# A change to a kernel

A Trainium2 kernel in raw Bass for eight cores. Each change is traced through the code before it is run; then its result is given, and at the end why.

## The inputs

From the reference program:

~~~python
kernel_name = 'mk_prb_d1_jaxref_1024_7b6613'
~~~

The reference program's inputs, by name, type and shape, before any split over the cores:

~~~text
L0_attn_x: float32 [16, 2048, 1024]
L0_attn_wq: float32 [1024, 1024]
L0_attn_wk: float32 [1024, 1024]
L0_attn_wv: float32 [1024, 1024]
L0_attn_wo: float32 [1024, 1024]
L0_attn_pope_bias: float32 [16, 64]
L0_ffn_cn_w1: float32 [1024, 1024]
L0_ffn_cn_b1: float32 [1024]
L0_ffn_cn_w2: float32 [1024, 512]
L0_ffn_cn_b2: float32 [512]
L0_ffn_cn_w3: float32 [512, 256]
L0_ffn_cn_b3: float32 [256]
L0_ffn_cn_w4: float32 [256, 1]
L0_ffn_cn_b4: float32 [1]
L0_ffn_gc_w1: float32 [1024, 512]
L0_ffn_gc_b1: float32 [512]
L0_ffn_gc_w2: float32 [512, 256]
L0_ffn_gc_b2: float32 [256]
L0_ffn_gc_w3: float32 [256, 1]
L0_ffn_gc_b3: float32 [1]
L0_ffn_adaptive_range: float32 [1]
~~~

## The kernel

This version passes the check below. Parts that the changes do not touch are left out, as marked.

~~~python
import numpy as np
import ml_dtypes
import concourse.bass as bass
import concourse.mybir as mybir
from concourse.bass_utils import run_bass_kernel_spmd
F32 = mybir.dt.float32
BF16 = mybir.dt.bfloat16
AF = mybir.ActivationFunctionType
ALU = mybir.AluOpType
AX = mybir.AxisListType
PI = float(np.pi)
S, BATCH, DM, NH = 2048, 2, 1024, 16
D = DM // NH
CK = DM // 128
NP = NH // 2
TB = S // 128
SQC = 1024
QT = 512
NCH = S // QT
C_B1, C_B2, C_B3, C_GB1, C_GB2, C_B4, C_GB3, C_AR, C_POPE, N_SM = 0, 8, 12, 14, 18, 20, 21, 22, 23, 31
class Order:
    def __init__(self):
        self.stages = []
        self.uses = {}
        self.counts = {}
        self.index = {}
        self.place = {}
        self.w = 0
    def add(self, kind, *key, bank=None):
        self.counts[kind] = self.counts.get(kind, 0) + 1
        self.index[(kind,) + key] = self.counts[kind]
        if bank:
            self.uses[bank] = self.uses.get(bank, 0) + 1
            self.place[(kind,) + key] = (bank, self.uses[bank])
        self.stages.append((kind, key))
    def wbank(self):
        self.w += 1
        return f"w{self.w % 2}"
    def nth(self, kind, *key):
        return self.index[(kind,) + key]
    def at(self, kind, *key):
        return self.place[(kind,) + key]
def order_of_work():
    o = Order()
    def qk_unit(s, j, w, ch):
        got = [("qk", s, j, w, ch, c) for c in range(CK)]
        got.append(("qexp", s, j, w, ch))
        got.append(("ln1p", s, j, w, ch))
        if ch % 2:
            got.append(("rope", s, j, w, ch // 2))
        return got
    def v_unit(s, half, tb):
        return [("v", s, half, tb, c) for c in range(CK)] + [("vev", s, half, tb)]
    def put(st):
        first = st[0] in ("qk", "v") and st[-1] == 0
        o.add(*st, bank=o.wbank() if first else None)
    def pv(s, n, later, now):
        j, i = n // 64, n % 64
        key = (s, j, i // 32, i // 16 % 2, i % 16)
        if i % 16 == 0:
            o.add("pvstart", *key[:4], bank="pv0")
            o.uses["pv1"] = o.uses.get("pv1", 0) + 1
        o.add("pv", *key)
        if i % 16 == 15:
            o.add("evac", *key[:4])
            for r in range(4):
                later.append((now + 2 + 2 * r, ("rcp",) + key[:4] + (r,)))
            later.append((now + 10, ("nmul",) + key[:4]))
    def attention(s):
        later = []
        for j in range(NP):
            fills = []
            if j + 1 < NP:
                for u in range(8):
                    fills += qk_unit(s, j + 1, u // 4, u % 4)
                    if j < 4 and u % 2:
                        fills += v_unit(s, 1, 4 * j + u // 2)
            k = 0
            while k < len(fills):
                if fills[k][0] == "ln1p":
                    tail = [fills.pop(k)]
                    if k < len(fills) and fills[k][0] == "rope":
                        tail.append(fills.pop(k))
                    k = min(k + 2, len(fills))
                    fills[k:k] = tail
                    k += len(tail)
                else:
                    k += 1
            side = {}
            if j == 0:
                side.setdefault(0, []).append(("ld_wv", s, 1))
            if j + 2 < NP:
                side.setdefault(0, []).append(("ld_wqk", s, j + 2))
            if j == 0:
                side.setdefault(0, []).append(("ones1", s))
            if j + 1 < NP:
                for r, i in enumerate((11, 13, 14, 28)):
                    side.setdefault(i, []).append(("ktab", s, j + 1, r))
            if j == 1:
                for c, i in enumerate((12, 15, 29, 31, 45, 47, 60, 62)):
                    side.setdefault(i, []).append(("gcsum", s, c))
            if s == 0 and 2 <= j < 6:
                for b in range(4):
                    tb = 4 * (j - 2) + b
                    side.setdefault(0 + 16 * b, []).append(("ldu", tb, 0))
                    side.setdefault(12 + 16 * b, []).append(("stat", 1, tb))
            if s == 0 and j == 6:
                side.setdefault(10, []).append(("rstd", 1))
            if j == NP - 1:
                side.setdefault(0, []).extend([("ld_w1", s), ("ld_wo", s), ("ld_gw1", s)])
                side.setdefault(40, []).append(("gc1", s))
            mm = [k for k, st in enumerate(fills) if st[0] in ("qk", "v")]
            total, given, pos = len(mm), 0, 0
            for i in range(64):
                n = j * 64 + i
                o.add("score", s, j, i // 32, i // 16 % 2, i % 16)
                ahead = 0
                while i % 16 == 2 and ahead < 4 and given < total and n > 2:
                    if fills[pos][0] in ("qk", "v"):
                        given += 1
                        ahead += 1
                    put(fills[pos])
                    pos += 1
                if n >= 2:
                    pv(s, n - 2, later, n)
                for st in side.get(i, ()):
                    if st[0] == "ldu":
                        o.add(*st, bank=f"u{st[1] % 2}")
                    elif st[0] == "gc1":
                        o.add(*st, bank=o.wbank())
                    else:
                        o.add(*st)
                due = [st for t, st in later if t <= n]
                later[:] = [(t, st) for t, st in later if t > n]
                for st in due:
                    o.add(*st)
                target = min(total, -(-total * (i + 1) // 60))
                while given < target or (pos < len(fills) and fills[pos][0] not in ("qk", "v")):
                    if fills[pos][0] in ("qk", "v"):
                        given += 1
                    put(fills[pos])
                    pos += 1
            while pos < len(fills):
                put(fills[pos])
                pos += 1
        for n in (NP * 64 - 2, NP * 64 - 1):
            pv(s, n, later, NP * 64)
        for _, st in later:
            o.add(*st)
    def lnorm(s, tb):
        o.add("lnorm", s, tb)
        o.add("lntr", s, tb, bank=f"s{tb % 2}")
    for s in range(BATCH):
        o.add("ld_wv", s, 0)
# ... lines 155 to 158 left out
        if s == 0:
            for tb in range(6):
                o.add("ldx0", tb, bank=f"l{tb % 6}")
            o.add("stat", 0, 0)
            o.add("stat", 0, 1)
            lnorm(0, 0)
            units = [(w, ch) for ch in range(NCH) for w in (1, 0)]
            late = []
            for t in range(TB):
                if t + 6 < TB:
                    o.add("ldx0", t + 6, bank=f"l{t % 6}")
                if t == 6:
                    o.add("ld_tabs", s)
                if t + 1 < TB:
                    lnorm(0, t + 1)
                if t == 9:
                    o.add("trig")
                    for r in range(4):
                        o.add("ktab", s, 0, r)
                if t >= 1:
                    for st in v_unit(s, 0, t - 1)[:-1]:
                        put(st)
                if t >= 2:
                    o.add("vev", s, 0, t - 2)
                if t + 2 < TB:
                    o.add("stat", 0, t + 2)
                if t in (10, 11, 12, 13):
                    w, half = t % 2, (t - 10) // 2
                    if half == 0:
                        for ch in range(2):
                            for st in qk_unit(s, 0, w, ch):
                                if st[0] == "rope":
                                    late.append(st)
                                else:
                                    put(st)
                if t in (12, 14):
                    o.add(*late.pop(0))
            for st in v_unit(s, 0, TB - 1)[:-1]:
                put(st)
            o.add("vev", s, 0, TB - 2)
            o.add("vev", s, 0, TB - 1)
            for w in (1, 0):
                for ch in (2, 3):
                    for st in qk_unit(s, 0, w, ch):
                        put(st)
            o.add("ld_wqk", s, 1)
            o.add("ld_small")
        else:
            o.add("ld_tabs", s)
            for r in range(4):
                o.add("ktab", s, 0, r)
            late = []
            for u in range(8):
                for st in qk_unit(s, 0, 1 - u // 4, u % 4):
                    if st[0] == "rope":
                        late.append(st)
                    else:
                        put(st)
                if u >= 2:
                    for st in v_unit(s, 0, u - 2):
                        put(st)
                if u % 2 == 0 and late:
                    o.add(*late.pop())
            for tb in range(6, TB):
                for st in v_unit(s, 0, tb):
                    put(st)
                if tb == 6:
                    o.add(*late.pop())
        attention(s)
        for b in range(2):
            o.add("ldx", s, b, bank=f"x{b}")
        if s == 0:
            o.add("ldu", 0, 1, bank="u0")
        o.add("negw", s)
        def unit(kind, q, ob):
            o.add(kind, s, q, ob, bank=o.wbank())
        due, ready = [], [0, 1]
        def flush(first=True):
            def fin1(tb):
                ready.remove(tb)
                o.add("fin1", s, tb)
                if tb + 2 < TB:
                    o.add("ldx", s, tb + 2, bank=f"x{tb % 2}")
            for tb in list(ready):
                if first and ("f4t", s, tb // 4, 2) in o.index:
                    fin1(tb)
            while due and ("fin1", s, due[0]) in o.index:
                tb = due.pop(0)
                o.add("fin2", s, tb)
                o.add("store", s, tb)
                if tb + 2 < TB:
                    ready.append(tb + 2)
        def fill(pool, n):
            for _ in range(min(n, len(pool))):
                kind, *key = pool.pop(0)
                if kind == "wo":
                    tb, h = key
                    while h == 0 and tb - 2 in due:
                        flush()
                    o.add("wo", s, tb, h, bank=f"s{tb % 2}" if h == 0 else None)
                    if h:
                        due.append(tb)
                else:
                    unit(kind, *key)
        def norm(tb):
            o.add("lnorm", 1, tb)
            if tb + 1 < TB:
                o.add("ldu", tb + 1, 1, bank="u0")
        def norm_out(tb, pool):
            if s:
                return
            if pool and pool[0][0] == "wo" and pool[0][2]:
                fill(pool, 1)
            flush()
            o.add("lntr", 1, tb, bank=f"s{tb % 2}")
        def outs(lo, hi):
            return [("wo", h // 2, h % 2) for h in range(2 * lo, 2 * hi)]
        def vu(kind, q, lo=0, hi=CK):
            return [(kind, q, ob) for ob in range(lo, hi)]
        for ob in range(CK):
            unit("u", 0, ob)
            if ob == 4:
                o.add("gca", s)
        def mixed(a, b):
            got = []
            while a or b:
                got += a[:2] + b[:2]
                a, b = a[2:], b[2:]
            return got
        fills = [vu("vv", 0) + vu("u", 1) + vu("vv", 1, 0, 4),
                 vu("vv", 1, 4) + mixed(outs(0, 4), vu("u", 2)) + vu("vv", 2, 0, 2),
                 vu("vv", 2, 2) + mixed(outs(4, 8), vu("u", 3)),
                 vu("vv", 3) + outs(8, 12) + (outs(12, 14) if s else [])]
        for q in range(NCH):
            pool = fills[q]
            extra = len(pool) - 20
            for it in range(3):
                for ob in range(4):
                    o.add("f2", s, q, it, ob, bank=o.wbank())
                if q == 0 and it == 0:
                    o.add("gc2", s, bank="pv1")
                    o.add("gcb", s)
                fill(pool, 1 if it else 2)
                flush()
                o.add("f3", s, q, it, 0, bank=o.wbank())
                fill(pool, 1 if it else 2)
                flush()
                if s == 0 and it:
                    norm_out(4 * q + 2 * it - 2, pool)
                    flush()
                    norm(4 * q + 2 * it - 1)
                o.add("f3", s, q, it, 1, bank=o.wbank())
                if q == 0 and it == 0:
                    o.add("gc3", s, bank="pv1")
                    o.add("gcc", s)
                fill(pool, 1)
                flush()
                if it < 2:
                    o.add("f4b", s, q, it, bank="pv0")
                o.add("f4t", s, q, it, bank="pv1")
                if it < 2:
                    for g in range(4):
                        fill(pool, 1)
                        o.add("mix", s, q, it + 1, g)
                    flush()
                    fill(pool, 1 + it + max(0, extra - it))
                    flush()
                    if s == 0:
                        if it:
                            norm_out(4 * q + 1, pool)
                        flush()
                        norm(4 * q + 2 * it)
                else:
                    fill(pool, len(pool))
                    norm_out(4 * q + 3, pool)
                    flush(q == 3)
        for tb in range(14 if s else 12, TB):
            fill(outs(tb, tb + 1), 2)
            flush()
    return o
def build_program():
    nc = bass.Bass("TRN2", target_bir_lowering=False)
    def inp(name, shape):
        return nc.dram_tensor(name, shape, F32, kind="ExternalInput").ap()
    x_d = inp("x", [BATCH, S, DM])
    wqk_d = inp("wqk", [NP, 128, 2 * CK * 128])
    wv_d = inp("wv", [2, 128, CK * 512])
    wo_d = inp("wo", [128, CK * DM])
    w1_d, w2_d, w3_d = inp("cnw1", [128, CK * DM]), inp("cnw2", [128, CK * 512]), inp("cnw3", [128, 4 * 256])
    w4_d = inp("cnw4", [128, 2 * 128])
    g1_d, g2_d, g3_d = inp("gcw1", [128, CK * 512]), inp("gcw2", [128, 4 * 256]), inp("gcw3", [128, 2 * 128])
    sm_d = inp("small", [128, N_SM])
    out_d = nc.dram_tensor("out", [BATCH, S, DM], F32, kind="ExternalOutput").ap()
    inv = 10000.0 ** (-(np.arange(D, dtype=np.float64) / D))
    fr = np.arange(S, dtype=np.float64)[None, :] * inv[:, None]
    cs, sn = np.cos(fr), np.sin(fr)
    tc_d = nc.inline_tensor(np.concatenate([cs, cs], 0).astype(ml_dtypes.bfloat16), "cosc").ap()
    ts_d = nc.inline_tensor(np.concatenate([sn, sn], 0).astype(ml_dtypes.bfloat16), "sinc").ap()
    ident_d = nc.inline_tensor(np.eye(128, dtype=ml_dtypes.bfloat16), "identc").ap()
    A = nc.alloc_sbuf_tensor
    sm, ident = A("sm", [128, N_SM], F32), A("ident", [128, 128], BF16)
    w3t, gw2t = A("w3t", [128, 4 * 256], BF16), A("gw2t", [128, 4 * 256], BF16)
    w4r, gw3r = A("w4r", [128, 256], BF16), A("gw3r", [128, 256], BF16)
    epsc = A("epsc", [128, 3], F32)
    ang, negb, cosb, sinb, msinb = [A(n, [128, NP], F32) for n in ("ang", "negb", "cosb", "sinb", "msinb")]
    bst = [A(f"bst{i}", [128, 12], F32) for i in range(2)]
    mv = A("mv", [128, BATCH * TB * 2], F32)
    rs = A("rs", [128, BATCH * TB], F32)
    gcv, hgp, hg1, hg2 = A("gcv", [128, CK], F32), A("hgp", [128, 4], F32), A("hg1", [128, 4], BF16), A("hg2", [128, 2], BF16)
    tgf, cA, cB, gtmp = A("tgf", [128, 1], F32), A("cA", [128, 1], F32), A("cB", [128, 1], F32), A("gtmp", [128, 2], F32)
    cb = [A(f"cb{p}", [128, QT], BF16) for p in range(2)]
    tzt = [A(f"tzt{p}", [128, 4], F32) for p in range(2)]
    ct = [[A(f"ct{p}_{it}", [128, 4], F32) for it in range(3)] for p in range(2)]
    cf = [[A(f"cf{p}_{n}", [128, 4], F32) for n in ("m", "al", "be", "m1", "m2", "s", "br", "nbr", "mr", "k1", "k2")] for p in range(2)]
    regions = {}
    top = 0
    for name, size in (("xn", 32), ("ai", 16), ("v0", 24), ("v1", 24), ("qk", 32), ("tab", 24), ("w", 16), ("pt", 6), ("pvs", 8), ("u", 8), ("ex", 8)):
        regions[name] = top
        top += size * 1024
    base, _ = nc.bump_sbuf(top)
    def R(name, region, at, width, dtype):
        return nc.alloc_sbuf_tensor_at(name, [128, width], dtype, offset=base + regions[region] + at)
    K = 1024
    xn = R("xn", "xn", 0, CK * S, BF16)
    ai = [R(f"ai{j}", "ai" if j < 4 else "v0", (j % 4) * 4 * K, S, BF16) for j in range(NP)]
    V = [R("V0", "v0", 0, TB * 768, BF16), R("V1", "v1", 0, TB * 768, BF16)]
    lx = [R(f"lx{i}", "v1", i * 4 * K, DM, F32) for i in range(6)]
    xt = [R(f"xt{i}", "v1", i * 8 * K, DM, F32) for i in range(2)]
    yt = [R(f"yt{i}", "v1", i * 8 * K + 4 * K, DM, F32) for i in range(2)]
    nw1 = R("nw1", "v1", 16 * K, 4 * DM, BF16)
    qe = [[R(f"qe{p}_{h}", "qk", p * 16 * K + h * 4 * K, S, BF16) for h in range(2)] for p in range(2)]
    ke = [[R(f"ke{p}_{h}", "qk", p * 16 * K + 8 * K + h * 4 * K, S, BF16) for h in range(2)] for p in range(2)]
    gw1 = R("gw1", "qk", 0, CK * 512, F32)
    h1 = [R("h1A", "v0", 16 * K, CK * QT, BF16), R("h1B", "qk", 0, CK * QT, BF16)]
    h2, h3 = R("h2", "qk", 8 * K, 4 * QT, BF16), R("h3", "qk", 12 * K, 2 * QT, BF16)
    tz = R("tz", "qk", 14 * K, QT, F32)
    ut_ = [R("ua", "qk", 16 * K, CK * QT, BF16), R("ub", "pvs", 0, CK * QT, BF16)]
    vt_ = [R("va", "qk", 24 * K, CK * QT, BF16), R("vb", "ex", 0, CK * QT, BF16)]
    mx = [R("mx0", "pt", 4 * K, 2 * QT, BF16), R("mx1", "u", 4 * K, 2 * QT, BF16)]
    alb = R("alb", "u", 6 * K, QT, BF16)
    Tc, Ts = R("Tc", "tab", 0, S, BF16), R("Ts", "tab", 4 * K, S, BF16)
    TcK, TsK = R("TcK", "tab", 8 * K, S, BF16), R("TsK", "tab", 12 * K, S, BF16)
    mag = [R(f"mag{i}", "tab", (16 + 2 * i) * K, 1024, BF16) for i in range(2)]
    etmp = R("etmp", "tab", 20 * K, 1024, F32)
    woT = R("woT", "tab", 0, CK * DM, BF16)
    w2t = R("w2t", "tab", 16 * K, CK * 512, BF16)
    wqk = [R(f"wqk{i}", "w", i * 4 * K, 2 * CK * 128, BF16) for i in range(2)]
    wvt = R("wvt", "w", 8 * K, CK * 512, BF16)
    w1t = R("w1t", "w", 0, CK * DM, BF16)
    pt = [R(f"pt{i}", "pt", i * 2 * K, SQC, BF16) for i in range(3)]
    xnb = [R(f"xnb{i}", "pt", i * 2 * K, DM, BF16) for i in range(2)]
    stg, rec = R("stg", "pvs", 0, SQC, F32), R("rec", "pvs", 4 * K, SQC, F32)
    ut = [R(f"ut{i}", "u", i * 4 * K, DM, F32) for i in range(2)]
    ps_s = [nc.alloc_psum_tensor(f"ps_s{i}", [128, 1024], F32) for i in range(2)]
    ps_pv = [nc.alloc_psum_tensor(f"ps_pv{i}", [128, 512], F32) for i in range(2)]
    ps_w = [nc.alloc_psum_tensor(f"ps_w{i}", [128, 512], F32) for i in range(2)]
    o = order_of_work()
    nth, at = o.nth, o.at
    LAST = TB * 4 * NP
# ... lines 418 to 424 left out
    sem = {n: nc.alloc_semaphore(n) for n in names}
    def pw(bank):
        return ps_w[int(bank[1])]
    def pe_program(pe):
        def free(bank, n):
            if n > 1:
                pe.wait_ge(sem[f"{bank}_free"], n - 1)
        pe.wait_ge(sem["ident_ld"], 16)
        for kind, key in o.stages:
            if kind == "lntr":
                s, tb = key
                bank, n = at(kind, *key)
                pe.wait_ge(sem["lnorm_done"], nth("lnorm", s, tb))
                free(bank, n)
                dst = ps_s[tb % 2].bitcast(BF16)
# ... lines 440 to 442 left out
            elif kind == "v":
                s, half, tb, c = key
                bank, n = at("v", s, half, tb, 0)
                if c == 0:
                    if tb == 0:
                        pe.wait_ge(sem["wv_ld"], 16 * nth("ld_wv", s, half))
                    if half == 0:
                        b, k = at("lntr", s, tb)
                        pe.wait_ge(sem[f"{b}_free"], k)
                    free(bank, n)
# ... lines 453 to 456 left out
            elif kind == "qk":
                s, j, w, ch, c = key
                bank, n = at("qk", s, j, w, ch, 0)
                if c == 0:
                    pe.wait_ge(sem[f"wqk_ld{j % 2}"], 16 * (s * 4 + j // 2 + 1))
                    if j == 0:
                        for tb in (4 * ch + 2, 4 * ch + 3):
                            b, k = at("lntr", s, tb)
                            pe.wait_ge(sem[f"{b}_free"], k)
                    free(bank, n)
# ... lines 467 to 470 left out
            elif kind == "score":
                s, j, hh, sq, blk = key
                n = nth("score", *key)
                if hh == 0 and sq == 0 and blk == 0:
                    pe.wait_ge(sem["rope_done"], max(nth("rope", s, j, w, 1) for w in range(2)))
                    if j == 0:
                        for b in range(2):
# ... lines 478 to 485 left out
            elif kind == "pv":
                s, j, hh, sq, blk = key
                n = nth("pv", *key)
                pe.wait_ge(sem["exp_done"], n)
                if blk == 0 and hh == 0 and sq == 0 and j % 4 == 0:
                    pe.wait_ge(sem["ones_done"], 2 * s + 1 + j // 4)
                if hh == 0 and sq == 0 and j in (0, 4):
                    b, k = v_bank[(s, j // 4, blk)]
                    pe.wait_ge(sem[f"{b}_free"], k)
                _, use = at("pvstart", s, j, hh, sq)
                at_v = blk * 768 + j % 4 * 192 + hh * 64
                for m in range(2):
                    if blk == 0:
                        free(f"pv{m}", use if m == 0 else use + pv1_off[s])
                    mm = pe.matmul(ps_pv[m][:], V[j // 4][:, at_v:at_v + 128], pt[(n - 1) % 3][:, m * 512:(m + 1) * 512],
                                   start=(blk == 0), stop=(blk == TB - 1))
                    if blk == TB - 1 and m == 0:
                        mm.then_inc(sem["pv0_full"], 1)
                if blk == TB - 1:
# ... lines 505 to 529 left out
            elif kind == "gc3":
# ... lines 531 to 535 left out
                mm.then_inc(sem["pv1_full"], 1)
            elif kind in ("u", "vv"):
                s, q, ob = key
                bank, n = at(kind, *key)
                if q == 0 and ob == 0:
                    pe.wait_ge(sem["w1_ld"], 16 * (s + 1)) if kind == "u" else pe.wait_ge(sem["negw_done"], s + 1)
                free(bank, n)
                for k in range(CK):
                    t = k if kind == "u" else (k + 4) % CK
                    if kind == "vv" and 2 <= t < 6:
                        lhs = nw1[:, (t - 2) * DM + ob * 128:(t - 2) * DM + (ob + 1) * 128]
                    else:
# ... lines 548 to 550 left out
            elif kind == "f2":
                s, q, it, ob = key
                bank, n = at(kind, *key)
                if ob == 0 and q == 0 and it == 0:
                    pe.wait_ge(sem["w2_ld"], 16 * (s + 1))
                free(bank, n)
                for k in range(CK):
                    if ob == 0 and it and k in (0, 4, 6):
                        pe.wait_ge(sem["mixg_done"], 2 * nth("mix", s, q, it, max(1, k // 2)))
                    if ob == 0 and it == 0 and k in (0, CK - 1):
                        for kk in ((CK - 3, CK - 2) if k == 0 else (k,)):
                            hb, hn = at("u", s, q, kk)
# ... lines 563 to 578 left out
            elif kind in ("f4b", "f4t"):
# ... lines 580 to 593 left out
                mm.then_inc(sem[f"{bank}_full"], 1)
            elif kind == "wo":
                s, tb, h = key
                bank, n = at("wo", s, tb, 0)
                if h == 0:
                    if tb == 0:
# ... lines 600 to 608 left out
    for kind, key in o.stages:
        if (kind,) + key in o.place:
            b, n = at(kind, *key)
            gone[b] = n
            if kind == "v":
                v_bank[key[:3]] = (b, n)
        if kind == "score" and key[1:] == (0, 0, 0, 0):
            s_used[(kind,) + key] = (gone["s0"], gone["s1"])
        if kind == "pvstart" and key[1:] == (0, 0, 0):
            pv1_off[key[0]] = gone.get("pv1", 0) + 1 - gone["pv0"]
    def act_program(act):
# ... lines 620 to 625 left out
        for kind, key in o.stages:
            if kind == "stat" and key[0] == 0 or kind == "rstd":
                if kind == "stat":
                    s, tb = key
                    lo, hi, need = tb, tb + 1, nth("stat", s, tb)
                else:
                    lo, hi, need = TB, 2 * TB, nth("stat", 1, TB - 1)
                act.wait_ge(sem["mv_done"], need)
                act.activation(rs[:, lo:hi], mv[:, 2 * lo + 1:2 * hi:2], AF.Ln, bias=epsc[:, 0:1], scale=1.0).then_inc(sem["rln_done"], 1)
                n_rln += 1
                act.wait_ge(sem["rln_done"], n_rln)
                act.activation(rs[:, lo:hi], rs[:, lo:hi], AF.Exp, bias=0.0, scale=-0.5).then_inc(sem["rs_done"], 1)
            elif kind == "lntr":
                s, tb = key
                bank, n = at(kind, *key)
# ... lines 641 to 689 left out
            elif kind == "u":
# ... lines 691 to 694 left out
                act.copy(ut_[q % 2][:, ob * QT:(ob + 1) * QT], pw(bank)[:]).then_inc(sem[f"{bank}_free"], 1)
            elif kind == "vv":
                s, q, ob = key
                bank, n = at(kind, *key)
# ... lines 699 to 722 left out
            elif kind == "f4t":
# ... lines 724 to 728 left out
                act.activation(tzt[q % 2][:], ps_pv[1][:, 0:4], AF.Tanh, bias=gtmp2[:], scale=0.5).then_inc(sem["pv1_free"], 1)
            elif kind == "fin1":
                s, tb = key
                q, b, i = tb // 4, tb % 4, tb % 2
                n = nth(kind, *key)
                sc, k1, k2 = [cf[q % 2][k][:, b:b + 1] for k in (5, 9, 10)]
                act.wait_ge(sem["coef_done"], s * NCH + q + 1)
                act.wait_ge(sem[f"x{i}_ld"], 16 * at("ldx", s, tb)[1])
                if at("ldx", s, tb)[1] > 1:
                    act.wait_ge(sem[f"out{i}_st"], 16 * (at("ldx", s, tb)[1] - 1))
                act.activation(yt[i][:, 0:256], xt[i][:, 0:256], AF.Identity, bias=k1, scale=sc)
                act.activation(yt[i][:, 256:768], xt[i][:, 256:768], AF.Identity, bias=k2, scale=sc)
# ... lines 741 to 743 left out
    for kind, key in o.stages:
        if kind == "pvstart":
            pv1_uses.append(at(kind, *key)[1] + pv1_off[key[0]])
    mix_steps = {}
    for kind, key in o.stages:
        if kind == "mix":
            mix_steps[key] = nth(kind, *key)
    def prev_chunk(s, q):
        return (s, q - 1) if q else (s - 1, NCH - 1)
    def dve_program(v):
        v.memset(epsc[:, 0:1], 1e-5)
# ... lines 755 to 757 left out
        v.wait_ge(sem["small_ld"], 16)
        v.tensor_scalar(ang[:], sm[:, C_POPE:C_POPE + NP], 0.0, -2 * PI, ALU.min, ALU.max).then_inc(sem["ang_done"], 1)
        v.wait_ge(sem["ang_done"], 2)
        v.tensor_scalar(gtmp[:, 0:1], sm[:, C_GB3:C_GB3 + 1], 0.5, None, ALU.mult)
# ... lines 762 to 764 left out
        for kind, key in o.stages:
# ... lines 766 to 771 left out
            elif kind == "ktab":
# ... lines 773 to 776 left out
                if r == 0:
                    if j == 0:
                        v.wait_ge(sem["tabs_ld"], 32 * (s + 1))
                    else:
                        v.wait_ge(sem["rope_done"], max(nth("rope", s, j - 1, w, 1) for w in range(2)))
                    v.tensor_scalar(TcK[:], Ts[:], msinb[:, j:j + 1], None, ALU.mult).then_inc(sem["ktab_done"], 1)
                elif r == 1:
# ... lines 784 to 790 left out
            elif kind == "stat":
                s, tb = key
                n = nth(kind, *key)
                src = ut[tb % 2] if s else lx[tb % 6]
                b, k = at("ldu", tb, 0) if s else at("ldx0", tb)
                v.wait_ge(sem[f"{b}_ld"], 16 * k)
                if n > 2:
# ... lines 798 to 801 left out
                v.bn_aggr(mv[:, 2 * (s * TB + tb):2 * (s * TB + tb) + 2], bst[n % 2][:]).then_inc(sem["mv_done"], 1)
            elif kind == "lnorm":
                s, tb = key
                n = nth(kind, *key)
# ... lines 806 to 809 left out
                if s:
                    b, c = at("ldu", tb, 1)
                    v.wait_ge(sem[f"{b}_ld"], 16 * c)
                if n > 2:
                    ps, ptb = divmod(n - 3, TB)
                    b, c = at("lntr", ps, ptb)
                    v.wait_ge(sem[f"{b}_full"], c)
                v.tensor_scalar(xnb[tb % 2][:], src[:], mv[:, 2 * k:2 * k + 1], rs[:, k:k + 1], ALU.subtract, ALU.mult).then_inc(sem["lnorm_done"], 1)
# ... lines 818 to 823 left out
            elif kind == "rope":
# ... lines 825 to 830 left out
                dst = (ke if w else qe)[j % 2]
                c0 = half * 1024
                for hh in range(2):
                    lo = hh * 64
                    v.tensor_mul(dst[hh][0:64, c0:c0 + 1024], mag[n % 2][lo:lo + 64, :], cs_[lo:lo + 64, c0:c0 + 1024])
                    op = v.tensor_mul(dst[hh][64:128, c0:c0 + 1024], mag[n % 2][lo:lo + 64, :], sn_[lo:lo + 64, c0:c0 + 1024])
                op.then_inc(sem["rope_done"], 1)
            elif kind == "evac":
# ... lines 839 to 847 left out
            elif kind == "rcp":
                s, j, hh, sq, r = key
                _, use = at("pvstart", s, j, hh, sq)
                v.wait_ge(sem["pv0_free"], use) if r < 2 else v.wait_ge(sem["pv1_free"], use + pv1_off[s])
                lo, hi = hh * 64, 64 - hh * 64
                v.reciprocal(rec[lo:lo + 64, r * 256:(r + 1) * 256], stg[hi:hi + 64, r * 256:(r + 1) * 256]).then_inc(sem["rcp_done"], 1)
            elif kind == "nmul":
                s, j, hh, sq = key
                n = nth(kind, *key)
                lo = hh * 64
                for m in range(2):
                    v.wait_ge(sem["rcp_done"], 4 * n - 2 + 2 * m)
                    v.tensor_mul(ai[j][lo:lo + 64, sq * SQC + m * 512:sq * SQC + (m + 1) * 512], stg[lo:lo + 64, m * 512:(m + 1) * 512],
                                 rec[lo:lo + 64, m * 512:(m + 1) * 512]).then_inc(sem["nmul_done"], 1)
            elif kind == "gcsum":
                s, c = key
                for tb in (TB - 2, TB - 1):
                    b, k = at("lntr", s, tb)
                    v.wait_ge(sem[f"{b}_free"], k)
                v.reduce_sum(gcv[:, c:c + 1], xn[:, c * S:(c + 1) * S], axis=AX.X).then_inc(sem["gcsum_done"], 1)
# ... lines 868 to 897 left out
            elif kind == "f4t":
# ... lines 899 to 903 left out
                if it == 2:
                    m, al, be, m1, m2, sc, br, nbr, mr, k1, k2 = cf[q % 2]
                    c1, c2, c3 = ct[q % 2]
                    b0 = s * TB + 4 * q
                    rq, mq = rs[:, b0:b0 + 4], mv[:, 2 * b0:2 * b0 + 8:2]
                    if s * NCH + q >= 2:
                        v.wait_ge(sem["twist_done"], 4 * (s * NCH + q - 1))
                    v.wait_ge(sem["ct_done"], k)
                    def step(op):
                        op.then_inc(sem["coef_step"], 1)
                    e = 11 * (s * NCH + q)
                    step(v.tensor_mul(m[:], c1[:], c2[:]))
                    step(v.tensor_add(be[:], c1[:], c2[:]))
                    step(v.tensor_mul(mr[:], mq, rq))
                    v.wait_ge(sem["coef_step"], e + 2)
                    step(v.tensor_scalar(al[:], m[:], -1.0, 1.0, ALU.mult, ALU.add))
                    step(v.tensor_mul(m1[:], c3[:], be[:]))
                    v.wait_ge(sem["coef_step"], e + 4)
                    step(v.tensor_mul(m2[:], c3[:], al[:]))
                    v.wait_ge(sem["coef_step"], e + 6)
                    step(v.tensor_sub(al[:], al[:], m1[:]))
                    step(v.tensor_add(be[:], be[:], m2[:]))
                    v.wait_ge(sem["coef_step"], e + 8)
# ... lines 927 to 940 left out
            elif kind == "mix":
# ... lines 942 to 951 left out
                if it == 1:
                    for ob in (2 * g, 2 * g + 1):
                        b, k = at("vv", s, q, ob)
                        v.wait_ge(sem[f"{b}_free"], k)
                    c_ = cb[0][:].unsqueeze(1).broadcast_to([128, 2, QT])
                    m2 = mx[g % 2][:].rearrange("p (a t) -> p a t", a=2)
                    if nth("mix", s, q, 1, 0) > 1 or g >= 2:
                        k = nth("mix", s, q, 1, g - 2) if g >= 2 else nth("mix", *prev_chunk(s, q), 1, g + 2)
                        v.wait_ge(sem["mixg_done"], 2 * k)
# ... lines 961 to 963 left out
                else:
# ... lines 965 to 971 left out
                    v.tensor_add(u2, u2, v2).then_inc(sem["mix_done"], 1)
            elif kind == "fin1":
                s, tb = key
                q, b, i = tb // 4, tb % 4, tb % 2
# ... lines 976 to 982 left out
            elif kind == "fin2":
                s, tb = key
                i = tb % 2
                bank, k = at("wo", s, tb, 0)
                v.wait_ge(sem["twist_done"], nth("fin1", s, tb))
                v.wait_ge(sem[f"{bank}_full"], k)
                v.tensor_add(yt[i][:], ps_s[tb % 2][:], yt[i][:]).then_inc(sem[f"{bank}_free"], 1)
    def pool_program(pool):
        for kind, key in o.stages:
            if kind == "ld_wv":
# ... lines 993 to 996 left out
                elif s:
                    b, n = at("vv", s - 1, NCH - 1, CK - 1)
                    pool.wait_ge(sem[f"{b}_full"], n)
                pool.dma_start(wvt[:], wv_d[half]).then_inc(sem["wv_ld"], 16)
            elif kind == "ld_wqk":
# ... lines 1002 to 1006 left out
                elif s:
                    b, n = at("vv", s - 1, NCH - 1, CK - 1)
                    pool.wait_ge(sem[f"{b}_full"], n)
                pool.dma_start(wqk[j % 2][:], wqk_d[j]).then_inc(sem[f"wqk_ld{j % 2}"], 16)
            elif kind == "vones":
                (s,) = key
                if s:
                    b, n = at("wo", s - 1, TB - 1, 0)
                    pool.wait_ge(sem[f"{b}_full"], n)
                pool.memset(V[0][:].rearrange("p (b x d) -> p b x d", x=3, d=64)[:, :, 1, :], 1.0).then_inc(sem["ones_done"], 1)
# ... lines 1017 to 1021 left out
            elif kind == "ones1":
# ... lines 1023 to 1025 left out
                else:
                    for i in range(2):
                        pool.wait_ge(sem[f"out{i}_st"], 16 * at("ldx", s - 1, TB - 2 + i)[1])
                pool.memset(V[1][:].rearrange("p (b x d) -> p b x d", x=3, d=64)[:, :, 1, :], 1.0).then_inc(sem["ones_done"], 1)
            elif kind == "ld_w1":
# ... lines 1031 to 1039 left out
    def sp_program(sp):
        for kind, key in o.stages:
# ... lines 1042 to 1050 left out
            elif kind == "ld_tabs":
                (s,) = key
                if s:
                    b, n = at("wo", s - 1, TB - 1, 0)
                    sp.wait_ge(sem[f"{b}_full"], n)
                sp.dma_start(Tc[:], tc_d).then_inc(sem["tabs_ld"], 16)
                sp.dma_start(Ts[:], ts_d).then_inc(sem["tabs_ld"], 16)
            elif kind == "ldu":
                tb, again = key
                b, n = at(kind, *key)
                if again:
                    if tb:
                        sp.wait_ge(sem["lnorm_done"], nth("lnorm", 1, tb - 1))
                    else:
                        sp.wait_ge(sem["mv_done"], nth("stat", 1, TB - 1))
# ... lines 1066 to 1068 left out
            elif kind == "ld_gw1":
                (s,) = key
                sp.wait_ge(sem["score_full"], nth("score", s, NP - 2, 1, 1, TB - 1))
                sp.dma_start(gw1[:], g1_d).then_inc(sem["gw1_ld"], 16)
            elif kind == "ldx":
                s, tb = key
                b, n = at(kind, *key)
                if tb < 2:
                    sp.wait_ge(sem["pv1_full"], pv1_uses[4 * NP * (s + 1) - 1])
                else:
                    sp.wait_ge(sem["twist_done"], nth("fin1", s, tb - 2))
                sp.dma_start(xt[tb % 2][:], x_d[s, tb * 128:(tb + 1) * 128, :]).then_inc(sem[f"{b}_ld"], 16)
            elif kind == "store":
                s, tb = key
                b, n = at("wo", s, tb, 0)
                sp.wait_ge(sem[f"{b}_free"], n)
                sp.dma_start(out_d[s, tb * 128:(tb + 1) * 128, :], yt[tb % 2][:]).then_inc(sem[f"out{tb % 2}_st"], 16)
        for i in range(2):
            sp.wait_ge(sem[f"out{i}_st"], 16 * o.uses[f"x{i}"])
    with nc.Block() as block:
# ... lines 1089 to 1092 left out
        block.sync(sp_program)
    return nc
_NC_CACHE = {}
def _get_nc(S, BATCH):
    key = (S, BATCH)
    if key not in _NC_CACHE:
        _NC_CACHE[key] = build_program()
    return _NC_CACHE[key]
def kernel(L0_attn_x, L0_attn_wq, L0_attn_wk, L0_attn_wv, L0_attn_wo, L0_attn_pope_bias,
           L0_ffn_cn_w1, L0_ffn_cn_b1, L0_ffn_cn_w2, L0_ffn_cn_b2, L0_ffn_cn_w3, L0_ffn_cn_b3,
# ... lines 1103 to 1109 left out
    def f32(a):
        return np.ascontiguousarray(np.asarray(a, np.float32))
    def rows(w):
        w = f32(w)
        return f32(w.reshape(w.shape[0] // 128, 128, w.shape[1]).transpose(1, 0, 2).reshape(128, -1))
    def cols(b):
        return f32(b).reshape(-1, 128).T
    wq, wk, wv, wo = f32(L0_attn_wq), f32(L0_attn_wk), f32(L0_attn_wv), f32(L0_attn_wo)
    pairs = [w.reshape(8, 128, 8, 128).transpose(0, 3, 2, 1) for w in (wq, wk)]
    wqk = f32(np.stack(pairs, 2).reshape(8, 128, 2048))
    wvT = f32(wv.reshape(2, 512, 8, 128).transpose(0, 3, 2, 1).reshape(2, 128, 4096))
    woT = f32(wo.reshape(1024, 8, 128).transpose(2, 1, 0).reshape(128, 8192))
    w4 = f32(L0_ffn_cn_w4).reshape(2, 128).T
    g3 = f32(L0_ffn_gc_w3).reshape(2, 128).T
# ... lines 1124 to 1128 left out
    shared = {
        "wqk": wqk, "wv": wvT, "wo": woT,
        "cnw1": rows(L0_ffn_cn_w1), "cnw2": rows(L0_ffn_cn_w2), "cnw3": rows(L0_ffn_cn_w3),
        "cnw4": f32(np.repeat(w4[:, :, None], 128, 2).reshape(128, 256)),
# ... lines 1133 to 1137 left out
    for c in range(n_cores):
        im = dict(shared)
        im["x"] = np.ascontiguousarray(x[c * bpc:(c + 1) * bpc])
        in_maps.append(im)
    res = run_bass_kernel_spmd(nc, in_maps, core_ids=list(range(n_cores)))
    return np.concatenate([r["out"] for r in res.results], axis=0)
~~~

## The check

Each version is built for the chip and then run in the instruction-level simulator with its race detector on. The run must end, and the outputs must be finite and agree with the reference within bounds. A version can fail by a data race, a semaphore race, a deadlock, NaN or inf, wrong values, a read of memory that it has not written, or a refusal by the build. The simulator fills memory that was never written with NaN and refuses most reads of bytes that still belong to an earlier tile.

## Change 1, to the kernel above

~~~diff
--- before.py
+++ after.py
@@ -234,23 +234,20 @@
             o.add(kind, s, q, ob, bank=o.wbank())
         due, ready = [], [0, 1]
         def flush(first=True):
-            def fin1(tb):
-                ready.remove(tb)
-                o.add("fin1", s, tb)
-                if tb + 2 < TB:
-                    o.add("ldx", s, tb + 2, bank=f"x{tb % 2}")
             for tb in list(ready):
                 if first and ("f4t", s, tb // 4, 2) in o.index:
-                    fin1(tb)
+                    ready.remove(tb)
+                    o.add("fin1", s, tb)
+                    if tb + 2 < TB:
+                        o.add("ldx", s, tb + 2, bank=f"x{tb % 2}")
             while due and ("fin1", s, due[0]) in o.index:
                 tb = due.pop(0)
                 o.add("fin2", s, tb)
                 o.add("store", s, tb)
-                if tb + 2 < TB:
-                    ready.append(tb + 2)
-        def fill(pool, n):
-            for _ in range(min(n, len(pool))):
-                kind, *key = pool.pop(0)
+                if 1 <= tb < TB - 1:
+                    ready.append(tb + 1)
+        def fill(units):
+            for kind, *key in units:
                 if kind == "wo":
                     tb, h = key
                     while h == 0 and tb - 2 in due:
@@ -261,79 +258,77 @@
                 else:
                     unit(kind, *key)
         def norm(tb):
-            o.add("lnorm", 1, tb)
-            if tb + 1 < TB:
-                o.add("ldu", tb + 1, 1, bank="u0")
-        def norm_out(tb, pool):
-            if s:
-                return
-            if pool and pool[0][0] == "wo" and pool[0][2]:
-                fill(pool, 1)
-            flush()
-            o.add("lntr", 1, tb, bank=f"s{tb % 2}")
-        def outs(lo, hi):
-            return [("wo", h // 2, h % 2) for h in range(2 * lo, 2 * hi)]
+            if s == 0:
+                o.add("lnorm", 1, tb)
+                if tb + 1 < TB:
+                    o.add("ldu", tb + 1, 1, bank="u0")
+        def norm_out(tb):
+            if s == 0:
+                o.add("lntr", 1, tb, bank=f"s{tb % 2}")
+        def wo(tb):
+            return [("wo", tb, 0), ("wo", tb, 1)]
         def vu(kind, q, lo=0, hi=CK):
             return [(kind, q, ob) for ob in range(lo, hi)]
         for ob in range(CK):
             unit("u", 0, ob)
             if ob == 4:
                 o.add("gca", s)
-        def mixed(a, b):
-            got = []
-            while a or b:
-                got += a[:2] + b[:2]
-                a, b = a[2:], b[2:]
-            return got
-        fills = [vu("vv", 0) + vu("u", 1) + vu("vv", 1, 0, 4),
-                 vu("vv", 1, 4) + mixed(outs(0, 4), vu("u", 2)) + vu("vv", 2, 0, 2),
-                 vu("vv", 2, 2) + mixed(outs(4, 8), vu("u", 3)),
-                 vu("vv", 3) + outs(8, 12) + (outs(12, 14) if s else [])]
         for q in range(NCH):
-            pool = fills[q]
-            extra = len(pool) - 20
+            pool = [vu("vv", 0) + vu("u", 1) + vu("vv", 1, 0, 4), vu("vv", 1, 4) + vu("u", 2) + vu("vv", 2, 0, 2),
+                    vu("vv", 2, 2) + vu("u", 3), vu("vv", 3)][q]
+            def take(n):
+                got, pool[:] = pool[:n], pool[n:]
+                return got
+            b = 4 * q - 4
+            a0, b0, c0, m0 = take(2), take(2), take(1), take(4)
+            if q == 0:
+                e0, a1, b1, c1, m1, e1, a2, b2 = take(2), take(1), take(1), take(1), take(4), take(2), [], []
+            elif q < 3:
+                e0, a1, b1, c1, m1, e1, a2, b2 = wo(b), wo(b + 1)[:1], wo(b + 1)[1:], take(1), take(4), wo(b + 2), wo(b + 3)[:1], wo(b + 3)[1:]
+            elif s:
+                e0, a1, b1, c1, m1, e1, a2, b2 = wo(b), wo(b + 1)[:1], wo(b + 1)[1:], [], wo(b + 2) + wo(b + 3), wo(b + 4), wo(b + 5)[:1], wo(b + 5)[1:]
+            else:
+                e0, a1, b1, c1, m1, e1, a2, b2 = wo(b), wo(b + 1)[:1], wo(b + 1)[1:], [], wo(b + 2), [], wo(b + 3)[:1], wo(b + 3)[1:]
+            phases = ((a0, b0, c0, m0, e0), (a1, b1, c1, m1, e1), (a2, b2, take(len(pool)), [], []))
             for it in range(3):
+                fa, fb, fc, fm, fe = phases[it]
                 for ob in range(4):
                     o.add("f2", s, q, it, ob, bank=o.wbank())
                 if q == 0 and it == 0:
                     o.add("gc2", s, bank="pv1")
                     o.add("gcb", s)
-                fill(pool, 1 if it else 2)
+                fill(fa)
                 flush()
                 o.add("f3", s, q, it, 0, bank=o.wbank())
-                fill(pool, 1 if it else 2)
-                flush()
-                if s == 0 and it:
-                    norm_out(4 * q + 2 * it - 2, pool)
-                    flush()
+                fill(fb)
+                if it:
+                    norm_out(4 * q + 2 * it - 2)
                     norm(4 * q + 2 * it - 1)
                 o.add("f3", s, q, it, 1, bank=o.wbank())
                 if q == 0 and it == 0:
                     o.add("gc3", s, bank="pv1")
                     o.add("gcc", s)
-                fill(pool, 1)
+                fill(fc)
                 flush()
                 if it < 2:
                     o.add("f4b", s, q, it, bank="pv0")
                 o.add("f4t", s, q, it, bank="pv1")
                 if it < 2:
                     for g in range(4):
-                        fill(pool, 1)
+                        fill(fm[g:g + 1])
                         o.add("mix", s, q, it + 1, g)
+                    fill(fe)
+                    if it:
+                        norm_out(4 * q + 1)
                     flush()
-                    fill(pool, 1 + it + max(0, extra - it))
-                    flush()
-                    if s == 0:
-                        if it:
-                            norm_out(4 * q + 1, pool)
-                        flush()
-                        norm(4 * q + 2 * it)
+                    norm(4 * q + 2 * it)
                 else:
-                    fill(pool, len(pool))
-                    norm_out(4 * q + 3, pool)
+                    norm_out(4 * q + 3)
                     flush(q == 3)
         for tb in range(14 if s else 12, TB):
-            fill(outs(tb, tb + 1), 2)
+            fill(wo(tb))
+            flush()
+        while due or ready:
             flush()
     return o
 def build_program():
~~~

### Trace

1. Hunks in order.
 - `flush`: `fin1` is inlined; after `fin2(tb)`, `ready` now receives `tb + 1` when `1 <= tb < TB - 1`, instead of `tb + 2`. Touches xt/yt, `x*_ld`, `out*_st`, `twist_done`, banks s0/s1.
 - `fill` takes a list. `norm` and `norm_out` carry the `s == 0` guard, and `norm_out` loses its leading flush and its completion of a half-issued wo.
 - `outs`, `mixed` and `fills` become per-chunk lists a0..b2; this moves u, vv (w0/w1) and wo (s0/s1).
 - The loop calls `fill(fa..fe)` with fewer flushes; the tail gains `while due or ready`.

2. Python level: do the unpackings match? Each branch gives eight values for `e0, a1, b1, c1, m1, e1, a2, b2`. `phases[it]` has five lists each. `outs` and `mixed` have no remaining printed caller. `fm[g:g+1]` on a short list yields an empty list, so the call is harmless.

3. Is every unit emitted exactly once? Chunk 0 has 20 entries: 2+2+1+4, then 2+1+1+1+4+2, total 20. Chunk 1 has 4+8+2=14: nine in it 0, then 1+4. Chunk 2 has 6+8=14, the same. Chunk 3 has 8: 2+2+1, and `take(4)` returns the last 3. The wo tiles are 0-3 in chunk 1, 4-7 in chunk 2, 8-11 in chunk 3 (8-13 when s=1), and the tail loop gives 12-15 or 14-15. Every `at` and `nth` lookup on these has an entry.

4. Are vv units placed before the mix that waits for them (`at("vv", s, q, ob)`)? Mix it=1, group g needs vv 2g and 2g+1.
 - Chunk 0: vv0-4 come before the mixes, vv5 before g=0, vv6 before g=1, vv7 before g=2.
 - Chunk 1: vv4-7 are in a0 and b0.
 - Chunk 2: vv2-6 come early, vv7 before g=0.
 - Chunk 3: vv5, 6, 7 come before g=0, 1, 2.
 All are ahead of need, so DVE waits on nothing later in the order.

5. f2 of chunk q waits at k=0 on the banks of u5 and u6, then on u7 at k=7. Could u5 and u6 now share a bank? Chunk 0 emits u1_5 (c1), then u1_6 and u1_7 (m1) with no w-bank unit between. Chunk 1 emits u2_5, 6, 7 likewise. Chunk 2 emits u3_3 (c1), then u3_4..7. `wbank` alternates, so u5 and u6 differ and the coverage holds. All eight u of q+1 precede its f2.

6. Does the new `ready` rule starve or loop for ever? Start `[0, 1]`. The first flush of chunk 1 places fin1(0), fin1(1), ldx(2), ldx(3). wo(0) then fin2(0): nothing is appended. wo(1) then fin2(1): appends 2. Then wo(2), fin1(2), fin2(2), append 3. Last: fin2(14) appends 15, and fin2(15) appends nothing. So tiles 2..15 each enter once, and `ready` and `due` both empty.

7. The inner loop `while h == 0 and tb - 2 in due: flush()` could spin if fin1(tb-2) is blocked on f4t. Worst case is s=1, chunk 3. After c1, fin2(9) is placed and ready=[10]. m1 emits wo(10), wo(11), giving due [10, 11]. wo(12,0) finds 10 in due: flush places fin1(10), fin2(10), and the loop ends. After wo(12), a flush places fin1(11), fin2(11). wo(13,0) finds 11 gone. due=[12,13] waits until `flush(q == 3)` after f4t(1,3,2), which places fin1(12), fin2(12). Tail: wo(14,0) needs 12 gone, true; its flush places fin1(13), fin2(13). wo(15,0) needs 13 gone, true; its flush places fin1(14), fin2(14). The final while places fin1(15), fin2(15). No spin.

8. The removed flush in `norm_out` is the sharpest suspicion: PE at lntr calls `free(bank, n)`, so the previous wo in that bank needs fin2 ahead of anything depending on lntr. For s=0, chunk 1:
 - lntr(4), s0: previous wo(0), with fin2(0) placed in the flush closing it 0.
 - lntr(5), s1: wo(1), whose fin2 comes from the flush after c1.
 - lntr(6), s0: wo(2), fin2 from the flush closing it 1.
 - lntr(7), s1: wo(3), fin2 from the flush after fc in it 2.
 Chunk 2 repeats this with wo(4..7) and lntr(8..11). Chunk 3: lntr(12) follows fin2(8), lntr(13) fin2(9), lntr(14) fin2(10), lntr(15) fin2(11). The order has no such cycle.

9. Could lntr land between the two halves of one wo in its bank? wo(1,0) and wo(1,1) are on s1; norm_out(4), on s0, comes after both. wo(3), wo(9) and wo(11) behave alike, and wo(10) is split only by a mix. No half is overwritten, and the bank use counts stay in step with the full increments.

10. yt and xt reuse: ACT fin1(tb) waits `out{i}_st` for all earlier stores of parity i. store(tb-2) precedes fin1(tb), because fin1(tb) now follows fin2(tb-1). ldx(tb+2) waits `twist_done` for fin1(tb). The new rule only delays fin1. At s=1, ldx(1,0) is use 9 and the wait is 128, eight earlier stores, all placed.

11. xnb reuse: lnorm(1,tb) waits the `lntr(1,tb-2)` full count; for example lnorm(6) follows lntr(4). ldu(tb+1) waits lnorm(tb). The placement per iteration is that of the earlier version.

12. cf reuse: f4t(q,2) waits `twist_done` at 4*(s*NCH+q-1). For s=0, q=2 that is 4, and fin1(0..3) lie in chunk 1. For s=1, q=0 it is 12, met by fin1(0..11) of batch 0. All are earlier in DVE order. fin1(11) reads its parity before f4t(3,2) writes the other one.

13. ut_ and vt_ parity reuse: u(2) and vv(2,0..1) are emitted in chunk 1, after all of chunk 0's f2 and mixes. ACT's own waits before those copies (691-694, 699-722) are left out, but the emission order satisfies any wait on chunk q-2. xn overwrite: vv(q) finishes in it 0, while lntr(1,4q) comes in it 1, so PE reads come first. The Trainium skill page on TensorE states that matmuls start and complete in program order.

14. Weighing: no fault was found. The riskiest new access is lntr into a wo bank without the prior flush; it is closed by `fill(fc)` followed by `flush()` and by the flush before `norm`. Remaining doubt lies in the omitted ACT and DVE waits. The forecast is that the version runs to the end with right values.

Verdict before the run: it passes the check (chance of passing: 87 in 100).

### Result

The version passed the check.

## Why change 1 passed

A near version deadlocked:

~~~text
DeadlockException: Deadlock detected!
simulate(): machine quiescent with 5 timeline(s) still parked — deadlock:
  Core 0: SP is stuck at I-20585 (EventSemaphore, just after kernel.py:1078): out1_st (Sem122) is 240 and must be >= 256. Everything found on this core that adds to it has run; SP I-20581 (DMACopy, kernel.py:1078) is the last in program order.
  Core 0: DVE is stuck at I-20596 (EventSemaphore, just after kernel.py:982): barrier_Pool_Activation_PE_DVE_SP_release (Sem97) is 0 and must be >= 1. PL I-20601 (EventSemaphore) would add 4, but comes 1 instruction after I-20600, where PL is stuck.
[cut]
~~~

From that version to this one:

~~~diff
--- before.py
+++ after.py
@@ -329,4 +329,6 @@
             fill(wo(tb))
             flush()
+        while due or ready:
+            flush()
     return o
 def build_program():
~~~

The weakest place is the end of batch 1. With `ready.append(tb + 1)`, tile 15 enters `ready` only when fin2(14) is placed. One `flush` runs its `ready` loop before its `due` loop, so it cannot also place fin1(15).

Recounted for s=1: `flush(q == 3)` places fin1(12) and fin2(12). The tail flush after wo(14) does tile 13, and the one after wo(15) does tile 14. That leaves ready=[15] and due=[15]. `while due or ready:` then places fin1(15), fin2(15) and store(15).

The near version differs only by lacking that loop, so batch 1's store(15) is never emitted. ldx(15) had already been placed with fin1(13), so `o.uses["x1"]` is 16 and SP's last wait asks for 256. Only 15 odd stores exist, giving 240, as the message says, with every increment found already run. Batch 0 ends without the loop, since there fin1(12) is placed by `flush(q == 3)` and the tail loop, starting at tile 12, retires each of 12 to 15.

The deciding rule comes from the code: every `ldx` counted in `o.uses[f"x{i}"]` needs a store of the same parity, since SP's last wait asks for 16 times that count.

The trace in hindsight. The forecast was right. Steps 6 and 7 decide it: the walk through batch 1 leaves tile 15 to the final `while`, which is the very loop whose absence stops the near version at 240 of 256. Step 14 ranks the lntr reuse of a wo bank as riskiest, while the near version shows the tail to be the tighter place. Step 8's order of fin2 before each lntr holds on recount. Step 13's order holds for any wait on chunk q-2, but that the left-out ACT lines wait on that chunk and on nothing later was a guess. The pass settles for the simulator that those hidden waits neither deadlock nor race; a run on a chip is not run.

To carry over. When a change to a work-order generator makes one item become ready only after another is retired, walk the queue to its last item and compare the number of emitted stores with the count that the final wait expects.
